# A change to a kernel

A Trainium2 kernel in raw Bass. Each change is traced through the code before it is run; then its result is given, and at the end why.

## The inputs

From the reference program:

~~~python
kernel_name = 'mk_vit_tower_d2_tok_img256_r4_3d72ec'
~~~

The reference program's inputs, by name, type and shape:

~~~text
x: float32 [64, 1, 64, 64]
L0_tok_W: float32 [64, 64]
L0_tok_b: float32 [64]
L0_attn_w_qkv: float32 [64, 192]
L0_attn_b_qkv: float32 [192]
L0_attn_w_proj: float32 [64, 64]
L0_attn_b_proj: float32 [64]
L0_attn_rel_pos_bias: float32 [8, 127]
L0_ffn_W_gat: float32 [64, 16]
L0_ffn_att_src: float32 [4, 4]
L0_ffn_att_dst: float32 [4, 4]
L0_ffn_b_gat: float32 [16]
L0_ffn_ln_gamma: float32 [16]
L0_ffn_ln_beta: float32 [16]
L0_ffn_W1: float32 [4, 64, 128]
L0_ffn_b1: float32 [4, 128]
L0_ffn_W2: float32 [4, 128, 64]
L0_ffn_b2: float32 [4, 64]
L0_ffn_edge_index: int32 [2, 262144]
L1_attn_Wq: float32 [64, 64]
L1_attn_bq: float32 [64]
L1_attn_Wk: float32 [64, 64]
L1_attn_bk: float32 [64]
L1_attn_Wv: float32 [64, 64]
L1_attn_bv: float32 [64]
L1_attn_Wl: float32 [64, 64]
L1_attn_bl: float32 [64]
L1_attn_gamma: float32 [64]
L1_attn_beta: float32 [64]
L1_ffn_gamma: float32 [64]
L1_ffn_beta: float32 [64]
L1_ffn_Wr: float32 [64, 8]
L1_ffn_br: float32 [8]
L1_ffn_W1: float32 [8, 64, 128]
L1_ffn_b1: float32 [8, 128]
L1_ffn_W2: float32 [8, 128, 64]
L1_ffn_b2: float32 [8, 64]
~~~

## The kernel

This version passes the check below. Parts that the changes do not touch are left out, as marked.

~~~python
import itertools
import math
from contextlib import ExitStack
import concourse.bass as bass
from concourse import mybir
F32 = mybir.dt.float32
BF16 = mybir.dt.bfloat16
F16 = mybir.dt.float16
I32 = mybir.dt.int32
ALU = mybir.AluOpType
ACT = mybir.ActivationFunctionType
AX = mybir.AxisListType
P = 128
D = 64
IMG = 64
WIN = 64
M = IMG * WIN
TILES = M // P
HD = 8
NH = D // HD
# ... lines 21 to 79 left out
class Memory:
# ... lines 81 to 84 left out
    def ps(self, name, shape, dt=F32):
        return self.ctx.enter_context(self.nc.psum_tensor(name, shape, dt))
    def sem(self, name):
        return self.ctx.enter_context(self.nc.semaphore(name))
class Stage:
    cooling = []
    def __init__(self, mem):
        self.nc, self.ctx, self.signals = mem.nc, ExitStack(), []
        m = Memory(mem.nc, self.ctx)
        self.sb, self.ps = m.sb, m.ps
# ... lines 95 to 112 left out
def allocate_constants(mem, a, k):
# ... lines 114 to 117 left out
    k.relbias = mem.sb("relbias", [P, NH, WIN])
# ... lines 119 to 129 left out
    k.wl1 = mem.sb("attn1_w", [P, 4, D])
# ... lines 131 to 141 left out
    def everywhere(v, n):
        return bass.AP(v.tensor, 0, [[0, P], [1, n]])
# ... lines 144 to 173 left out
    for n, (w, b) in enumerate((("Wq", "bq"), ("Wk", "bk"), ("Wv", "bv"), ("Wl", "bl"))):
        loads += [(k.wl1[0:D, n, :], a[f"L1_attn_{w}"]), (k.wl1[D:D + 1, n, :], row(a[f"L1_attn_{b}"]))]
    return loads
def tokenize(nc, mem, a, k, h, xT_all, edges, lists, loads):
# ... lines 178 to 182 left out
    pT = [mem.ps(f"patchT_ps{b}", [D, 8, P]) for b in range(2)]
    ph = [mem.ps(f"token_ps{b}", [P, 8, D]) for b in range(2)]
    weight_rows, weight_ps = mem.sb("wtok_rows", [D, D]), mem.ps("wtok_ps", [D, D])
    bias_rows, bias_ps = mem.sb("bias_rows", [WIN, NH, WIN]), mem.ps("bias_ps", [P, NH, WIN])
    reverse = mem.sb("reverse", [WIN, 2, WIN])
# ... lines 188 to 191 left out
        mem.sem(x) for x in ("constants_filled", "weights_padded", "xT_padded", "constants_selected",
                             "headmask_made", "patch_ones"))
    weight_turned, weight_ready, bias_turned, folds = (
        mem.sem(x) for x in ("wtok_turned", "wtok_ready", "window_bias_turned", "folds_made"))
    cut, turned, copied, mapped, saved = (
        mem.sem(f"patch_{x}") for x in ("cut", "turned", "copied", "mapped", "saved"))
    with nc.Block() as block:
        @block.sync
        def _(sp):
# ... lines 201 to 206 left out
            sp.dma_start(bias_rows[:], bass.AP(a["L0_attn_rel_pos_bias"].tensor, 0,
                                               [[1, WIN], [2 * WIN - 1, NH], [1, WIN]])).then_inc(bias_loaded, 16)
# ... lines 209 to 214 left out
        def _(pool):
# ... lines 216 to 219 left out
            pool.memset(k.wl1[:], 0.0).then_inc(padded, 1)
# ... lines 221 to 224 left out
            pool.affine_select(reverse[:], reverse[:], [[0, 2], [1, WIN]], ALU.not_equal, 1.0,
                               base=1 - WIN, channel_multiplier=1).then_inc(selected, 1)
# ... lines 227 to 307 left out
def normalize(nc, mem, k, h, xn, xT, call, projections, weight=None, out=None, affine=None,
              beside=None, halves=None, offset=None, idle=None, residual=False):
# ... lines 310 to 429 left out
def window_attention(nc, mem, k, xT, h, edges, lists):
    qk = [mem.sb(f"wa_qk{b}", [P, 2, WIN]) for b in range(2)]
    kbd = [mem.sb(f"wa_kbd{b}", [P, NH // 2, WIN]) for b in range(2)]
    mask = mem.sb("wa_headmask", [P, NH // 2])
    vbd = [mem.sb(f"wa_vbd{b}", [P, 2, NH // 2, 2, HD + 1]) for b in range(2)]
    sc = [mem.sb(f"wa_scores{b}", [P, NH, WIN]) for b in range(2)]
    pr = [mem.sb(f"wa_probs{b}", [P, NH, WIN]) for b in range(2)]
# ... lines 437 to 440 left out
    oT = [mem.sb(f"wa_oT{b}", [D + 1, P]) for b in range(2)]
    qkv_ps = [mem.ps("wa_qkv_ps", [P, 512])] * 2
    edges.stage(mem)
    s_ps = mem.ps("wa_s_ps", [P, 2, 2, NH // 2, WIN])[:, :, 0]
    t_ps = [mem.ps(f"wa_t_ps{b}", [P, NH // 2, P]) for b in range(2)]
    o_ps = [mem.ps(f"wa_o_ps{b}", [P, 512]) for b in range(2)]
# ... lines 447 to 454 left out
    with nc.Block() as block:
# ... lines 456 to 459 left out
        def _(pool):
            def keys(c, b, first):
# ... lines 462 to 464 left out
                pool.tensor_tensor(kbd[b][:], bc_at(qk[b][:, 1, :], 1, NH // 2),
                                   bc(mask[:], WIN), ALU.mult).then_inc(kbd_ready, 1)
# ... lines 467 to 473 left out
        def _(pe):
            def qkv(c, b, first):
# ... lines 476 to 479 left out
                for r in range(2):
                    half = xT[:, c * P + r * WIN:c * P + (r + 1) * WIN]
                    for j in range(2):
                        pe.matmul(qkv_ps[b][r * D:(r + 1) * D, j * WIN:(j + 1) * WIN],
                                  k.wqkv[:, j * D:(j + 1) * D], half)
                for r in range(2):
                    window = xT[:, c * P + r * WIN:c * P + (r + 1) * WIN]
                    for t in range(2):
                        out = qkv_ps[b][t * WIN:(t + 1) * WIN, 2 * D + r * (D // 2):2 * D + (r + 1) * (D // 2)]
# ... lines 489 to 491 left out
            def scores(c, b, first):
# ... lines 493 to 497 left out
                for g in range(2):
                    for r in range(2):
                        dims = slice(r * D + g * D // 2, r * D + (g + 1) * D // 2)
                        ins = pe.matmul(s_ps[r * WIN:(r + 1) * WIN, g], qk[b][dims, 0, :], kbd[b][dims])
# ... lines 502 to 512 left out
            def values(c, b, first):
# ... lines 514 to 517 left out
                for r in range(2):
                    for g in range(NH // 2):
                        ins = pe.matmul(o_ps[b][r * WIN:(r + 1) * WIN, OW * g:OW * (g + 1)],
                                        prT[b][:, g, r * WIN:(r + 1) * WIN], vbd[b][:, r, g])
# ... lines 522 to 526 left out
            def project(c, b):
                pe.wait_ge(oT_ready, c + 1)
                pe.matmul(o_ps[b][:, 256:256 + D], oT[b][:], k.wproj[:]).then_inc(proj_done, 1)
# ... lines 530 to 555 left out
        def _(act):
            act.wait_ge(zeroed, 2)
            def queries(c, b, first):
# ... lines 559 to 561 left out
                act.activation(qk[b][:].rearrange("d j s -> d (j s)"), qkv_ps[b][:, 0:2 * WIN],
                               ACT.Copy).then_inc(qk_ready, 1)
            def values(c, b, first):
# ... lines 565 to 567 left out
                for t in range(2):
                    half = slice(t * WIN, (t + 1) * WIN)
# ... lines 570 to 583 left out
            def outT(c, b):
                act.wait_ge(o_turned, c + 1)
                act.activation(oT[b][0:D, :], o_ps[b][0:D, 128:256], ACT.Copy).then_inc(oT_ready, 1)
# ... lines 587 to 609 left out
        def _(dve):
            def bias(c, b, first):
# ... lines 612 to 614 left out
                dve.scalar_tensor_tensor(sc[b][:].rearrange("p (g h) j -> p g (h j)", g=2),
                                         s_ps.rearrange("p g h j -> p g (h j)"), -float(HD) ** -0.5,
# ... lines 617 to 629 left out
            def add(c, b):
                dve.wait_ge(proj_done, c + 1)
                dve.tensor_tensor(h[:, bass.ds(c, 1), :].rearrange("p a d -> p (a d)"),
                                  h[:, bass.ds(c, 1), :].rearrange("p a d -> p (a d)"),
# ... lines 634 to 639 left out
            for b in range(2):
                for x in range(2):
                    dve.memset(vbd[b][x * WIN:(x + 1) * WIN, :, :, x, HD:HD + 1], 1.0).then_inc(ones, 1)
                dve.memset(oT[b][D:D + 1, :], 1.0).then_inc(ones, 1)
# ... lines 644 to 658 left out
class EdgeLists:
# ... lines 660 to 672 left out
        self.counts, self.before = mem.sb("found_counts", [P, TILES]), mem.sb("found_before", [P, TILES])
# ... lines 674 to 697 left out
    def stage(self, mem):
        self.bank = mem.ps("edge_bank", [P, 512])
# ... lines 700 to 931 left out
    def reduce_counts(self, pool):
        pool.wait_ge(self.counted, 1)
        pool.partition_all_reduce(self.top[:, 0:1], self.stat[:, 0:1], P, bass.bass_isa.ReduceOp.max)\
            .then_inc(self.reduced, 1)
    def find_more(self, dve):
# ... lines 937 to 946 left out
        with dve.Fori(0, trips) as i:
# ... lines 948 to 952 left out
            dve.tensor_copy(self.more[:, bass.ts(i, 8)], eight).then_inc(self.found_more, 1)
            dve.wait_ge(self.found_more, 3 * i + 3)
def graph_router(nc, mem, a, k, hg, edges, lists, xT, ys, gates, h):
# ... lines 956 to 971 left out
        mem.sem(x) for x in ("src_rows_ready", "dst_rows_ready", "src_max_ready", "src_top_ready", "dst_table_ready",
                             "nobody_ready"))
    src_stored, last_loaded, dst_stored = (
        mem.sem(x) for x in ("src_rows_stored", "last_row_loaded", "dst_rows_stored"))
    self_shift, last_shift, self_exp, last_exp = (
        mem.sem(x) for x in ("self_shifted", "last_shifted", "self_exp", "last_exp"))
    sview = srow[:, :, W:NSRC]
    dview, mview = drow[:, :, 0:GH], drow[:, :, GH:NDST]
    acc = mem.ps("edge_acc", [P, 2, 512])
# ... lines 981 to 1021 left out
    both = [loop.ps(f"edge_both{b}", [P, 512]) for b in range(2)]
# ... lines 1023 to 1036 left out
    h_ps = [loop.ps(f"moe0_h_ps{b}", [P, 512]) for b in range(2)]
    y_ps, yT_ps = loop.ps("moe0_y_ps", [P, 512]), loop.ps("moe0_yT_ps", [P, 4, P])
# ... lines 1039 to 1045 left out
    h_done, gelu_done, y_done, y_saved, y_turned, rows_saved = (mem.sem("moe0_" + x) for x in (
        "h_done", "gelu_done", "y_done", "y_saved", "y_turned", "rows_saved"))
# ... lines 1048 to 1060 left out
    with nc.Block() as block:
        @block.vector
        def _(dve):
# ... lines 1064 to 1122 left out
            def more_keys(i, ahead):
# ... lines 1124 to 1126 left out
                entries = edges.more[:, bass.ds(GX * i + GX, GX)] if ahead else edges.more[:, 0:GX]
# ... lines 1128 to 1281 left out
            for turn, (q, bank) in enumerate(((0, h_ps[0]), (2, y_ps), (1, h_ps[1]))):
# ... lines 1283 to 1288 left out
        def _(pool):
            def gather(c):
# ... lines 1291 to 1293 left out
                for j in range(RCH):
                    x = RCH * c + j
                    pool.indirect_dma_start(gs[b][:, j, :], None, srow_dram,
                                            bass.IndirectOffsetOnAxis(edges.src_index[:, x:x + 1], axis=0))\
                        .then_inc(gathered[b], 16)
            pool.wait_ge(max_ready, 1)
            pool.partition_all_reduce(top[:], mx[:], P, bass.bass_isa.ReduceOp.max).then_inc(top_ready, 1)
            pool.wait_ge(src_stored, 32)
            for c in range(RCHUNKS):
# ... lines 1303 to 1305 left out
                if c == MIDDLE:
# ... lines 1307 to 1309 left out
                    with pool.Fori(0, trips) as i:
                        pool.wait_ge(more_keyed, 2 * i + 2)
                        pool.sem_inc(k.pool_passed, 1)
                        for j in range(GX):
                            pool.indirect_dma_start(xgs[:, j, :], None, srow_dram,
                                                    bass.IndirectOffsetOnAxis(xsi[:, j:j + 1], axis=0))\
                                .then_inc(more_src, 16)
                            pool.indirect_dma_start(xgd[:, j, :], None, drow_dram,
                                                    bass.IndirectOffsetOnAxis(xdi[:, j:j + 1], axis=0))\
                                .then_inc(more_dst, 16)
        @block.sync
        def _(sp):
            def load_lo(c):
                if c > 1:
                    sp.wait_ge(dst_done, c - 1)
                sp.dma_start(lo_row[c % 2][:], bass.AP(edges.lo_dram.tensor, c * RCH * P, [[0, P], [1, RCH * P]]))\
# ... lines 1326 to 1331 left out
            sp.dma_start(last[:], bass.AP(srow_dram.tensor, (M - 1) * NSRC, [[0, P], [1, NSRC]]))\
# ... lines 1333 to 1342 left out
        def _(act):
            def gelu(u):
                act.wait_ge(h_done, u + 1)
                if u > 1:
                    act.wait_ge(y_done, u // 2)
                act.activation(hs[u % 2], h_ps[u % 2][:], ACT.Gelu).then_inc(gelu_done, 1)
            def save(c):
                act.wait_ge(y_done, c + 1)
                if c > 1:
                    act.wait_ge(y_turned, c - 1)
                act.activation(y[c % 2][:], y_ps[:], ACT.Identity, bias=k.b2_0[:, c % 2:c % 2 + 1])\
                   .then_inc(y_saved, 1)
# ... lines 1355 to 1419 left out
        def _(pe):
# ... lines 1421 to 1459 left out
            def output(c):
                pe.wait_ge(gelu_done, 2 * c + 2)
                if c > 0:
                    pe.wait_ge(y_saved, c)
                for r in range(2):
                    ins = pe.matmul(y_ps[r * D:(r + 1) * D, :], w2[:, 2 * (c % 2) + r, :], hs[r])
                ins.then_inc(y_done, 1)
            def turn(c):
                pe.wait_ge(y_saved, c + 1)
# ... lines 1469 to 1526 left out
            sum_quarter(2, y_ps)
# ... lines 1528 to 1532 left out
    def __init__(self, mem, lower, E, scores, gates, name, shared=False):
# ... lines 1534 to 1574 left out
def experts(nc, mem, k, x2, logits, gates, h, out):
# ... lines 1576 to 1588 left out
    h_ps = [mem.ps(f"moe1_h_ps{b}", [P, 2, 512]) for b in range(2)]
    y_ps = [mem.ps(f"moe1_y_ps{b}", [P, 512]) for b in range(2)]
    G_ps, small_ps = mem.ps("moe1_G_ps", [P, 512]), mem.ps("moe1_small_ps", [P, 512])
    g_ps, f_ps = small_ps[0:4 * R, 0:2 * P].rearrange("r (s q) -> r s q", s=2), small_ps[:, 2 * P:4 * P]
    (cleared, picked, pick_ready, split, g_turned, gT_ready, spread, G_ready, h_done, gelu_done, y_done, weighted,
     added, folded, summed) = (mem.sem("moe1_" + x) for x in (
         "cleared", "picked", "pick_ready", "split", "g_turned", "gT_ready", "spread", "G_ready", "h_done",
         "gelu_done", "y_done", "weighted", "added", "folded", "summed"))
    stored = mem.sem("output_stored")
    with nc.Block() as block:
        @block.tensor
        def _(pe):
# ... lines 1601 to 1608 left out
            def output(u):
# ... lines 1610 to 1612 left out
                for a in range(2):
                    ins = pe.matmul(y_ps[u % 2][a * D:(a + 1) * D, :], w2[:, u % E, :], hs[u % 2][:, a])
                ins.then_inc(y_done, 1)
# ... lines 1616 to 1661 left out
        def _(act):
            def gelu(u):
                act.wait_ge(h_done, u + 1)
                if u > 1:
                    act.wait_ge(y_done, u - 1)
# ... lines 1667 to 1690 left out
                elif e == E - 2 and i + 1 < UNITS // E:
                    turned(i + 1)
                gate(u)
        @block.vector
        def _(dve):
            def weigh(u):
                e = u % E
                dve.wait_ge(y_done, u + 1)
                dve.wait_ge(G_ready, u + 1)
                if u > 1:
                    dve.wait_ge(added, u - 1)
                dve.scalar_tensor_tensor(tmp[u % 2][:], y_ps[u % 2][:], k.b2_cols[:, e:e + 1], G[u % 2][:], ALU.add,
                                         ALU.mult).then_inc(weighted, 1)
            def total(v):
                dve.wait_ge(folded, v + 1)
                tiles = h[:, 4 * v:4 * v + 4, :].rearrange("p t d -> p (t d)")
                dve.tensor_tensor(tiles, tiles, f_ps, ALU.add).then_inc(summed, 1)
            def form_gates(i):
                tiles = slice(8 * i, 8 * i + 8)
                yield from top.choose(dve, tiles)
                source = gates[:, tiles]
                for j in range(3):
                    dve.tensor_copy(part[j][:, tiles], source).then_inc(split, 1)
                    dve.wait_ge(split, 8 * i + 3 * j + 1)
                    dve.tensor_copy(parts[:, tiles, j, :], part[j][:, tiles]).then_inc(split, 1)
                    if j < 2:
                        dve.tensor_tensor(rest[:, tiles], source, part[j][:, tiles], ALU.subtract).then_inc(split, 1)
                        source = rest[:, tiles]
                    dve.wait_ge(split, 8 * i + min(3 * j + 3, 8))
                    if j == 0:
                        yield
            top.shift(dve)
            for _ in form_gates(0):
                pass
            for u in range(UNITS):
                i, e = divmod(u, E)
                weigh(u)
                if e == 0 and i + 1 < UNITS // E:
                    ahead = form_gates(i + 1)
                if i + 1 < UNITS // E:
                    next(ahead, None)
                if i > 0 and e in (3, 5):
                    total(2 * i - 2 + (e == 5))
            total(2 * (UNITS // E) - 2)
            total(2 * (UNITS // E) - 1)
        @block.gpsimd
        def _(pool):
            pool.memset(pick_small[:], 0.0).then_inc(cleared, 1)
            pool.wait_ge(cleared, 1)
            for j in range(3):
                pool.affine_select(pick_small[:], pick_small[:], [[-1, E], [-2 * R, 2], [-R, 2]], ALU.not_equal, 1.0,
                                   base=-j * E, channel_multiplier=1).then_inc(picked, 1)
                pool.wait_ge(picked, j + 1)
            for u in range(UNITS):
                i, e = divmod(u, E)
                pool.wait_ge(weighted, u + 1)
                if e == 0:
                    if i > 1:
                        pool.wait_ge(folded, 2 * i - 2)
                    pool.tensor_copy(acc[i % 2][:], tmp[u % 2][:]).then_inc(added, 1)
                else:
                    pool.wait_ge(added, u)
                    pool.tensor_tensor(acc[i % 2][:], acc[i % 2][:], tmp[u % 2][:], ALU.add).then_inc(added, 1)
        @block.sync
        def _(sp):
            tokens = out.rearrange("(t r) s d -> (r s) t d", r=2)
            for i in range(4):
                sp.wait_ge(summed, 2 * i + 2)
                tiles = slice(i * TILES // 4, (i + 1) * TILES // 4)
                sp.dma_start(tokens[:, tiles, :], h[:, tiles, :]).then_inc(stored, 16)
            sp.wait_ge(stored, 64)
def image_attention(nc, mem, k, xT, yT, stats):
    xs = [mem.sb(f"ia_x{b}", [P, 4, 2, WIN]) for b in range(2)]
    qk = [mem.sb(f"ia_qk{b}", [P, 2, 4, WIN]) for b in range(2)]
    v = [mem.sb(f"ia_v{b}", [WIN, 8, D]) for b in range(2)]
    sc = [mem.sb(f"ia_scores{b}", [P, 4, WIN]) for b in range(2)]
    ex = [mem.sb(f"ia_exp{b}", [P, 4, WIN]) for b in range(2)]
    pr = [mem.sb(f"ia_probs{b}", [P, 4, WIN]) for b in range(2)]
    prT = [mem.sb(f"ia_probsT{b}", [WIN, 4, P]) for b in range(2)]
    oT = [mem.sb(f"ia_oT{b}", [P, 512]) for b in range(2)]
# ... lines 1771 to 1777 stand in the diff
             "y_saved", "counted", "ones", "xs_zeroed", "oT_zeroed")
    (x_ready, qk_done, v_done, qk_ready, v_ready, scores_done, max_done, shifted, exp_done, sum_done, rsum_done,
     probs_done, turned, probsT_ready, o_done, oT_ready, y_done, y_saved, counted, ones, xs_zeroed, oT_zeroed) = (
         mem.sem("ia_" + x) for x in names)
    n = 8
    def steps(eng, step):
        step(0, 0, True)
        step(1, 1, True)
        with eng.Fori(1, n // 2 - 1) as i:
            for b in range(2):
                step(2 * i + b, b, False)
        step(n - 2, 0, False)
        step(n - 1, 1, False)
    def has(c, more):
        return not isinstance(c, int) or c + more < n
    with nc.Block() as block:
        @block.gpsimd
        def _(pool):
# ... lines 1796 to 1801 stand in the diff
                pool.wait_ge(rsum_done, c + 1)
                if not first:
                    pool.wait_ge(turned, c - 1)
                pool.tensor_tensor(pr[b][:], ex[b][:], bc(rs[b][:], WIN), ALU.mult).then_inc(probs_done, 1)
            def step(c, b, first):
                if has(c, 2):
                    take(c + 2, b, False)
                if has(c, 1):
                    normal(c + 1, 1 - b, isinstance(c, int) and c == 0)
            for b in range(2):
                pool.memset(xs[b][D:P], 0.0).then_inc(xs_zeroed, 1)
            pool.wait_ge(xs_zeroed, 2)
            take(0, 0, True)
            take(1, 1, True)
            normal(0, 0, True)
            steps(pool, step)
        @block.tensor
        def _(pe):
            def queries(c, b, first):
                pe.wait_ge(x_ready, c + 1)
                if not first:
                    pe.wait_ge(oT_ready, c - 1)
                pe.sem_inc(k.pe_passed, 1)
                for j in range(2):
                    for r in range(2):
                        out = qk_ps[b][r * D:(r + 1) * D, j * 256:(j + 1) * 256]
                        ins = pe.matmul(out.rearrange("d (a s) -> d a s", a=4), k.wl1[:, j, :], xs[b][:, :, r, :])
# ... lines 1829 to 1835 stand in the diff
                ins.then_inc(v_done, 1)
            def scores(c, b, first):
                pe.wait_ge(qk_ready, c + 1)
                if not first:
                    pe.wait_ge(shifted, c - 1)
                pe.sem_inc(k.pe_passed, 1)
                for p in range(2):
                    for r in range(2):
                        half = slice(r * D, (r + 1) * D)
                        pe.matmul(s_ps[b][half, p, :], qk[b][half, 0, p, :], qk[b][half, 1, p, :])
            def more_scores(b):
                for p in range(2, 4):
                    for r in range(2):
                        half = slice(r * D, (r + 1) * D)
                        ins = pe.matmul(s_ps[b][half, p, :], qk[b][half, 0, p, :], qk[b][half, 1, p, :])
                ins.then_inc(scores_done, 1)
            def turn(c, b, first):
                pe.wait_ge(probs_done, c + 1)
                if not first:
                    pe.wait_ge(probsT_ready, c - 1)
                pe.sem_inc(k.pe_passed, 1)
                for p in range(4):
                    ins = pe.transpose(t_ps[b][:, p, :], pr[b][:, p, :], k.ident[:])
                ins.then_inc(turned, 1)
            def values_out(c, b):
                pe.wait_ge(probsT_ready, c + 1)
                pe.wait_ge(v_ready, c + 1)
                pe.sem_inc(k.pe_passed, 1)
                for w in range(8):
                    ins = pe.matmul(qk_ps[b][0:D, w * WIN:(w + 1) * WIN], v[b][:, w, :],
                                    prT[b][:, w // 2, w % 2 * WIN:(w % 2 + 1) * WIN])
# ... lines 1867 to 1874 stand in the diff
                    scores(c + 1, 1 - b, isinstance(c, int) and c == 0)
# ... lines 1876 to 1885 stand in the diff
                values_in(b, b, True)
                if b == 0:
                    scores(0, 0, True)
                    more_scores(0)
            steps(pe, step)
        @block.scalar
        def _(act):
            def queries(c, b, first):
                act.wait_ge(qk_done, c + 1)
                if not first:
                    act.wait_ge(scores_done, c - 1)
                act.activation(qk[b][:].rearrange("d j a s -> d (j a s)"), qk_ps[b][:], ACT.Copy)\
                   .then_inc(qk_ready, 1)
            def values_in(c, b, first):
                act.wait_ge(v_done, c + 1)
                if not first:
                    act.wait_ge(o_done, c - 1)
                act.activation(v[b][:].rearrange("s w d -> s (w d)"), v_ps[b][:], ACT.Copy).then_inc(v_ready, 1)
            def exps(c, b, first):
                act.wait_ge(shifted, c + 1)
                if not first:
                    act.wait_ge(probs_done, c - 1)
                act.activation(ex[b][:], sc[b][:], ACT.Exp, scale=1.0 / D).then_inc(exp_done, 1)
            def turn(c, b, first):
                act.wait_ge(turned, c + 1)
                if not first:
                    act.wait_ge(o_done, c - 1)
                act.activation(prT[b][:], t_ps[b][:], ACT.Copy).then_inc(probsT_ready, 1)
            def output(c, b, first):
                act.wait_ge(o_done, c + 1)
                if not first:
                    act.wait_ge(y_done, c - 1)
                act.activation(oT[b][0:D, :], qk_ps[b][0:D, :], ACT.Copy).then_inc(oT_ready, 1)
            def step(c, b, first):
                turn(c, b, first)
                output(c, b, first)
# ... lines 1922 to 1929 stand in the diff
            exps(0, 0, True)
            values_in(1, 1, True)
            steps(act, step)
        @block.vector
        def _(dve):
            for b in range(2):
                dve.memset(oT[b][D:P, :], 0.0).then_inc(oT_zeroed, 1)
            dve.wait_ge(oT_zeroed, 2)
            for b in range(2):
                dve.memset(oT[b][D:D + 1, :], 1.0).then_inc(ones, 1)
            def shift(c, b, first):
                dve.wait_ge(scores_done, c + 1)
                dve.tensor_reduce(mx[b][:], s_ps[b][:], AX.X, ALU.max).then_inc(max_done, 1)
                dve.wait_ge(max_done, c + 1)
                if not first:
                    dve.wait_ge(exp_done, c - 1)
                dve.tensor_tensor(sc[b][:], s_ps[b][:], bc(mx[b][:], WIN), ALU.subtract).then_inc(shifted, 1)
            def sums(c, b, first):
                dve.wait_ge(exp_done, c + 1)
                dve.tensor_reduce(sm[b][:], ex[b][:], AX.X, ALU.add).then_inc(sum_done, 1)
                dve.wait_ge(sum_done, c + 1)
                if not first:
                    dve.wait_ge(probs_done, c - 1)
# ... lines 1953 to 1959 stand in the diff
                    sums(c + 1, 1 - b, isinstance(c, int) and c == 0)
                save(c, b)
                dve.wait_ge(y_saved, c + 1)
                dve.bn_stats(stats[:, bass.ts(c, 6)], yT[:, bass.ts(c, 512)]).then_inc(counted, 1)
            shift(0, 0, True)
            sums(0, 0, True)
            steps(dve, step)
def batch_norm_add(nc, mem, k, xT, yT, stats, h):
    mv = mem.sb("bn_mv", [D, 4])
    z = [mem.sb(f"bn_z{b}", [D, 512]) for b in range(2)]
    r = [mem.sb(f"bn_r{b}", [D, 512]) for b in range(2)]
    t_ps = [mem.ps(f"bn_ps{b}", [P, 4, D]) for b in range(2)]
    step, var_ready, std_ready, scaled, relued, turned, added = (
        mem.sem("bn_" + x) for x in ("step", "var_ready", "std_ready", "scaled", "relued", "turned", "added"))
    n = 8
    with nc.Block() as block:
        @block.vector
        def _(dve):
            dve.bn_aggr(mv[:, 0:2], stats[:]).then_inc(var_ready, 1)
            dve.wait_ge(std_ready, 1)
            dve.reciprocal(mv[:, 3:4], mv[:, 2:3]).then_inc(step, 1)
            dve.wait_ge(step, 1)
            dve.tensor_tensor(mv[:, 3:4], mv[:, 3:4], k.bn[:, 0:1], ALU.mult).then_inc(step, 1)
            dve.wait_ge(step, 2)
            def scale(c, b, first):
                if not first:
                    dve.wait_ge(relued, c - 1)
                dve.tensor_scalar(z[b][:], yT[:, bass.ts(c, 512)], mv[:, 0:1], mv[:, 3:4], ALU.subtract,
                                  ALU.mult).then_inc(scaled, 1)
            def add(c, b):
                dve.wait_ge(turned, c + 1)
                dve.tensor_tensor(h[:, bass.ts(c, 4), :], h[:, bass.ts(c, 4), :], t_ps[b][:], ALU.add)\
                   .then_inc(added, 1)
            scale(0, 0, True)
            scale(1, 1, True)
            scale(2, 0, False)
            scale(3, 1, False)
            with dve.Fori(1, n // 2 - 1) as i:
                for b in range(2):
                    add(2 * i + b - 2, b)
                    scale(2 * i + b + 2, b, False)
            for c in (n - 2, n - 1):
                add(c - 2, c % 2)
            for c in (n - 2, n - 1):
                add(c, c % 2)
        @block.scalar
        def _(act):
            act.wait_ge(var_ready, 1)
            act.activation(mv[:, 2:3], mv[:, 1:2], ACT.Sqrt, bias=k.eps[0:D, 0:1]).then_inc(std_ready, 1)
            def relu(c, b, first):
                act.wait_ge(scaled, c + 1)
                if not first:
                    act.wait_ge(turned, c - 1)
                act.activation(r[b][:], z[b][:], ACT.Relu, bias=k.bn[:, 1:2]).then_inc(relued, 1)
            twice(act, n, relu)
        @block.tensor
        def _(pe):
            def turn(c, b, first):
                pe.wait_ge(relued, c + 1)
                if not first:
                    pe.wait_ge(added, c - 1)
                pe.sem_inc(k.pe_passed, 1)
                for t in range(4):
                    ins = pe.transpose(t_ps[b][:, t, :], r[b][:, t * P:(t + 1) * P], k.ident[0:D, 0:D])
                ins.then_inc(turned, 1)
            twice(pe, n, turn)
class Names:
    pass
def program(nc, a, out):
    Stage.cooling = []
    with ExitStack() as ctx:
        mem = Memory(nc, ctx)
        k = Names()
        h = mem.sb("h", [P, TILES, D])
        xn = mem.sb("xn", [P, TILES, D])
        xT_padded = mem.sb("xT", [P, M])
        xT = xT_padded[0:D + 1, :]
        k.big = mem.sb("squares", [P, TILES, D])
        k.ln_s = mem.sb("ln_stats", [P, 5, TILES])
        k.ln_xs = [mem.sb(f"ln_xs{b}", [P, 4, D]) for b in range(2)]
# ... lines 2040 to 2049 left out
        def norm(name, **kw):
            with stage() as m:
                if "halves" in kw:
                    k.ln_pT = [m.ps(f"{name}_pT{b}", [P, 256]) for b in range(2)]
                    k.ln_pj = [m.ps(f"{name}_pj{b}", [P, 2, 512]) for b in range(2)]
                else:
                    k.ln_pT = [m.ps(f"{name}_pT{b}", [D, 512]) for b in range(2)]
                    k.ln_pj = [m.ps(f"{name}_pj{b}", [P, 4, GH * GE]) for b in range(2)]
                idle = m.ps(f"{name}_idle", [P, 512]) if "weight" in kw else None
# ... lines 2059 to 2082 left out
        with stage() as m:
            yT = m.sb("yT", [D, M])
            stats = m.sb("bn_stats", [D, 8 * 6])
            with stage() as m2:
                image_attention(nc, m2, k, xT, yT, stats)
            with stage() as m2:
                batch_norm_add(nc, m2, k, xT, yT, stats, h)
# ... lines 2090 to 2099 left out
def kernel(**inputs):
# ... lines 2101 to 2109 left out
    out = nc.dram_tensor("out_h", (IMG, WIN, D), F32, kind="ExternalOutput").ap()
    program(nc, args, out)
    return run_bass_kernel_spmd(nc, [arrays], core_ids=[0]).results[0]["out_h"]
~~~

## The check

Each version is built for the chip and then run in the instruction-level simulator with its race detector on. The run must end, and the outputs must be finite and agree with the reference within bounds. A version can fail by a data race, a semaphore race, a deadlock, NaN or inf, wrong values, a read of memory that it has not written, or a refusal by the build. The simulator fills memory that was never written with NaN and refuses most reads of bytes that still belong to an earlier tile. The race detector takes semaphore waits and drains, with what follows from them, as order. Queue order serves between TensorE's matmuls and transposes, except in the row-tile case below; on another engine it does not order a compute instruction's write after an earlier compute instruction's read, whatever the distance. It also counts as data races, when nothing orders them, two engines on one PSUM bank and 32-partition quadrant, reads included; two matmuls from different row tiles of one tiling mode into one bank and quadrant; and two Pool instructions in which different Q7 cores both read or both write the same 16 partitions, the cores being counted from each operand's start partition. A wait on an engine's compute instruction covers its earlier compute instructions. Most reads of SBUF or PSUM bytes last written under another tensor's name are refused, padding included.

## Change 1, to the kernel above

~~~diff
--- before.py
+++ after.py
@@ -1771,7 +1771,9 @@
     mx, sm, rs = ([mem.sb(f"ia_{x}{b}", [P, 4]) for b in range(2)] for x in ("max", "sum", "rsum"))
     qk_ps = [mem.ps(f"ia_qk_ps{b}", [P, 512]) for b in range(2)]
     v_ps = [mem.ps(f"ia_v_ps{b}", [D, 512]) for b in range(2)]
-    s_ps = [mem.ps(f"ia_s_ps{b}", [P, 4, WIN]) for b in range(2)]
+    s_both = mem.ps("ia_s_ps", [P, 2, 4, WIN])
+    s_ps = [s_both[:, b] for b in range(2)]
+    y_ps = mem.ps("ia_y_ps", [D, 512])
     t_ps = [mem.ps(f"ia_t_ps{b}", [WIN, 4, P]) for b in range(2)]
     names = ("x_ready", "qk_done", "v_done", "qk_ready", "v_ready", "scores_done", "max_done", "shifted", "exp_done",
              "sum_done", "rsum_done", "probs_done", "turned", "probsT_ready", "o_done", "oT_ready", "y_done",
@@ -1796,6 +1798,7 @@
             def take(c, b, first):
                 if not first:
                     pool.wait_ge(v_done, c - 1)
+                    pool.wait_ge(qk_done, c - 1)
                 pool.tensor_copy(xs[b][0:D + 1].rearrange("d a r s -> d (a r s)"), xT[:, bass.ts(c, 512)])\
                     .then_inc(x_ready, 1)
             def normal(c, b, first):
@@ -1829,7 +1832,8 @@
                 ins.then_inc(qk_done, 1)
             def values_in(c, b, first):
                 if not first:
-                    pe.wait_ge(y_saved, c - 1)
+                    pe.wait_ge(v_ready, c - 1)
+                    pe.wait_ge(x_ready, c + 1)
                     pe.sem_inc(k.pe_passed, 1)
                 for w in range(8):
                     ins = pe.matmul(v_ps[b][:, w * D:(w + 1) * D], xs[b][:, w // 2, w % 2, :], k.wl1[:, 2, :])
@@ -1867,8 +1871,10 @@
                 ins.then_inc(o_done, 1)
             def project(c, b):
                 pe.wait_ge(oT_ready, c + 1)
+                if not isinstance(c, int) or c > 0:
+                    pe.wait_ge(y_saved, c)
                 pe.sem_inc(k.pe_passed, 1)
-                pe.matmul(v_ps[b][:], k.wl1[:, 3, :], oT[b][:]).then_inc(y_done, 1)
+                pe.matmul(y_ps[:], k.wl1[:, 3, :], oT[b][:]).then_inc(y_done, 1)
             def step(c, b, first):
                 turn(c, b, first)
                 if has(c, 1):
@@ -1876,10 +1882,11 @@
                 values_out(c, b)
                 if has(c, 1):
                     more_scores(1 - b)
+                if has(c, 2):
+                    values_in(c + 2, b, False)
                 project(c, b)
                 if has(c, 2):
                     queries(c + 2, b, False)
-                    values_in(c + 2, b, False)
             pe.wait_ge(ones, 2)
             for b in range(2):
                 queries(b, b, True)
@@ -1922,8 +1929,8 @@
                 if has(c, 1):
                     exps(c + 1, 1 - b, isinstance(c, int) and c == 0)
                 if has(c, 2):
+                    values_in(c + 2, b, False)
                     queries(c + 2, b, False)
-                    values_in(c + 2, b, False)
             queries(0, 0, True)
             values_in(0, 0, True)
             queries(1, 1, True)
@@ -1953,7 +1960,7 @@
                 dve.reciprocal(rs[b][:], sm[b][:]).then_inc(rsum_done, 1)
             def save(c, b):
                 dve.wait_ge(y_done, c + 1)
-                dve.tensor_copy(yT[:, bass.ts(c, 512)], v_ps[b][:]).then_inc(y_saved, 1)
+                dve.tensor_copy(yT[:, bass.ts(c, 512)], y_ps[:]).then_inc(y_saved, 1)
             def step(c, b, first):
                 if has(c, 1):
                     shift(c + 1, 1 - b, isinstance(c, int) and c == 0)
~~~

### Trace

1. The hunks in order.
 - PSUM: `ia_s_ps0/1` become one tensor `ia_s_ps` `[P, 2, 4, WIN]` with views `s_both[:, b]`; a new `ia_y_ps` `[D, 512]` is added.
 - Pool `take`: an extra wait on `qk_done`.
 - PE `values_in`: the wait on `y_saved` becomes waits on `v_ready` and `x_ready`.
 - PE `project`: waits on `y_saved` for c > 0 and writes `y_ps` instead of `v_ps[b]`.
 - PE `step`: `values_in(c + 2)` moves ahead of `project(c)`; `queries(c + 2)` is now last.
 - ACT `step`: `values_in` and `queries` swap.
 - DVE `save`: reads `y_ps`.

2. PSUM space. `qk_ps` takes 2 x 2048 bytes, `v_ps` 2 x 2048, `s_both` 2*4*64*4 = 2048, `y_ps` 2048 and `t_ps` 2 x 4*128*4 = 2 x 2048. The sum is 16384 bytes, 8 banks, which is all of PSUM. Could a longer-lived PSUM tensor push it over? `experts` allocates `h_ps` 2 x 4096, `y_ps` 2 x 2048, `G_ps` 2048 and `small_ps` 2048, also 16384, in the same program, so nothing program-wide holds PSUM. The stage around `image_attention` adds only `yT` and `bn_stats`, both SBUF. Each tensor is a whole bank, so no matmul straddles a bank whether or not the allocator pads.

3. View legality. `s_ps[b][half, p, :]` now indexes an access pattern rather than a tensor. The window kernel does the same with `wa_s_ps`, sliced `[:, :, 0]` and then `s_ps[r * WIN:(r + 1) * WIN, g]`. `[:]` gives `[P, 4, WIN]` as before. DVE reads one PSUM input, plus `mx` from SBUF.

4. Bank sharing of the two score buffers. Can PE write `s_ps[1 - b]` while DVE reads `s_ps[b]`? The Trainium skill's PSUM page says two engines on the same bank and quadrant collide whatever the columns. The printed wait on `shifted` in a non-first `scores(c + 1)` is `shifted >= c`, which by itself covers shift(c-1), not shift(c). But PE runs `turn(c)` first, with `pe.wait_ge(probs_done, c + 1)`. That count comes from `normal(c)`, which waits `rsum_done >= c + 1`, whose `sums(c)` follows `shift(c)` on DVE and waits `exp_done >= c + 1`, and that in turn waits `shifted >= c + 1`.
 - First trip: `scores(0)` in the prologue; `turn(0)` needs probs_done 1, so shift(0) is done; then scores(1) writes.
 - Middle, c = 4: `turn(4)` needs probs_done 5, hence shifted 5; then scores(5).
 - Last, c = 6: probs_done 7, shifted 7, then scores(7). Step 7 writes no scores.
 In the other direction, shift(c+1) waits `scores_done >= c + 2`, incremented by the last of `more_scores`. PE's next write to the bank, scores(c+2), stands behind `turn(c + 1)`. The bank alternates strictly.

5. Row tiles and written bits in that bank. r = 0 uses rows 0-63 into partitions 0-63, r = 1 rows 64-127 into 64-127. Different row tiles thus never share a quadrant, for either b. Every output is a single matmul, so clearing bits in the bank loses no partial sum. All 4 columns blocks and both halves of a view are written before DVE reads it.

6. `take(c)` overwrites `xs[b]`, read by queries(c-2) and values_in(c-2). Since the order on PE is now values, then queries, `v_done` alone would leave queries(c-2) uncovered. The added `pool.wait_ge(qk_done, c - 1)` names exactly the (c-1)th `qk_done`, that of queries(c-2). For c = 2 both counts are 1, supplied by the prologue. Both reads are ordered.

7. `values_in(c)` on PE, non-first. It now precedes `queries(c)`, so it can no longer lean on the x_ready wait there; `pe.wait_ge(x_ready, c + 1)` supplies it. The write to `v_ps[b]` must follow ACT's copy of c-2: `v_ready >= c - 1` is that copy. Is a DVE read of `v_ps` left? `save` now reads `y_ps`, so dropping `y_saved` here removes no needed order. The first two calls follow `queries(b, b, True)`, which waits x_ready.

8. `project(c)` and the single `y_ps`. Write after read: `save(c - 1)` is the c-th `y_saved`, and PE waits `y_saved >= c`. At c = 0 there is nothing to wait for; c = 1 waits 1; inside the loop c is 2..5, not an int, so the wait is always emitted; c = 7 waits 7. Read after write: `dve.wait_ge(y_done, c + 1)`. The matmul covers all of `[D, 512]`, under the name `ia_y_ps`. `oT[b]` is still guarded by ACT's `y_done >= c - 1`.

9. ACT swap. `values_in(c + 2)` waits v_done c+3 and o_done c+1, so `v[b]` is free. `queries(c + 2)` waits qk_done c+3 and scores_done c+1, so `qk[b]` is free. PE's `queries(c + 2)` into `qk_ps[b]` waits oT_ready c+1, after `output(c)` has read it.

10. Deadlock, taking step c.
 - PE values_in(c+2) needs x_ready c+3: Pool take(c+2) needs v_done and qk_done c+1, both made by PE in step c-2 or the prologue. v_ready c+1 was already met in `values_out(c)`.
 - ACT: turn(c), output(c) (o_done c+1, before project), exps(c+1) (shifted c+2, from scores_done c+2, before project), values_in(c+2) (before project), queries(c+2) (PE after project).
 - PE project(c) needs oT_ready c+1, given by `output(c)`, and y_saved c. DVE gives the latter in step c-1 after shift(c) and sums(c), both already implied by `turn(c)`, and after y_done c, from project(c-1). No arrow returns to project(c).
 - PE queries(c+2) then needs x_ready c+3 and oT_ready c+1, both available.
 With the old ACT order, queries before values would not match PE's new order; the swap matches. For c = 6 and 7 `has(c, 2)` is false on all engines. Every count reaches 8.

11. Semaphore order. `qk_done`, `v_ready`, `x_ready` and `y_saved` each have one incrementing engine and rise by one; no clear is added. The extra waiting engines bring no new increment. `pe_passed` receives as many increments as before, and each new wait stands ahead of its `sem_inc`.

12. Lines 95 to 112, the body of `Stage`, are not printed; the verdict does not lean on them beyond the size argument of step 2.

13. Weighing: no fault is found. The riskiest new access is the scores write into the bank shared by both buffers while DVE may be reducing; `pe.wait_ge(probs_done, c + 1)` in `turn`, ahead of `scores(c + 1)`, closes it through `rsum_done` and `shifted`. Next comes `xs[b]` being refilled, closed by the `qk_done` wait. The version is expected to pass.

Verdict before the run: it passes the check (chance of passing: 91 in 100).

### Result

The version passed the check. It also gave the right result on a Trainium2 chip.

## Why change 1 passed

A near version failed with a data race:

~~~text
RaceCondition: Single-core race (core 0)
READ(ia_x0) without proper synchronization with prior op WRITE(ia_x0) which is Pool instruction #283, but this READ is only synchronized with Pool instructions through #282.
Prior Instruction I-6896 :  PL TensorCopy wait:S[ia_v_done]>=1 out=[dt.float32@ia_x0_set:[[512, 65], [1, 512]]] in=[dt.float32@xT_set+1024:[[4096, 65], [1, 512]]]  update:S[ia_x_ready]++1
Current Instruction I-7014 :  PE Matmult out=[dt.float32@ia_v_ps0_set:[[512, 64], [1, 64]]] in=[dt.float32@attn1_w_set+128:[[256, 128], [1, 64]], dt.float32@ia_x0_set:[[512, 128], [1, 64]]] start_tensor_calc=True stop_tensor_calc=True tile_size=(128, 64) tile_position=(0, 0) 
~~~

From that version to this one:

~~~diff
--- before.py
+++ after.py
@@ -1799,4 +1799,5 @@
                 if not first:
                     pool.wait_ge(v_done, c - 1)
+                    pool.wait_ge(qk_done, c - 1)
                 pool.tensor_copy(xs[b][0:D + 1].rearrange("d a r s -> d (a r s)"), xT[:, bass.ts(c, 512)])\
                     .then_inc(x_ready, 1)
@@ -1833,4 +1834,5 @@
                 if not first:
                     pe.wait_ge(v_ready, c - 1)
+                    pe.wait_ge(x_ready, c + 1)
                     pe.sem_inc(k.pe_passed, 1)
                 for w in range(8):
~~~

The easiest place to break was `values_in(c + 2)` on PE. The change moves it ahead of `project(c)` and so ahead of `queries(c + 2)`, whose `pe.wait_ge(x_ready, c + 1)` used to cover its reads of `xs[b]`. This version repeats that wait inside `values_in`.

The near version lacked it, and the message names the pair: I-6896, Pool's copy into `ia_x0` with `S[ia_v_done]>=1`, which is `take(2)`, and I-7014, the matmul from `ia_x0` into `ia_v_ps0`, which is `values_in(2)`. PE was ordered only through Pool #282, likely `normal(0)`, through the `probs_done` wait in `turn(0)`. `take(2)` is the next Pool instruction, #283. The deciding rule comes from the code and the message: an engine's read of another engine's compute write needs order that reaches that write, such as a wait on the writer itself or on a later compute instruction of the writer's engine.

The other differing line, `pool.wait_ge(qk_done, c - 1)`, is not in the message. It also looks redundant (not run alone): before `take(c)`, Pool's `normal(c - 2)` waits on `rsum_done`, which follows `scores_done` of c-2 and hence `queries(c - 2)` on PE.

The shared score bank holds because `pe.wait_ge(probs_done, c + 1)` in `turn(c)` implies `shift(c)` has finished before `scores(c + 1)` writes. The skill's PSUM page makes bank and quadrant the unit.

The trace in hindsight. The forecast was right. Step 7 decided it: it notes that `values_in` can no longer lean on the wait in `queries` and names the `x_ready` line that the near run lacked. Step 4 correctly closes the shared bank.

Step 6 is false in "`v_done` alone would leave queries(c-2) uncovered" as a general statement. For c = 2 and 3 the prologue issues `queries` before `values_in`, so `v_done` covers both. For c = 4 to 7 the `rsum_done` wait in the earlier `normal(c - 2)` already covers the read.

Step 12 marks `Stage` as left out. The pass settles the doubt about PSUM space in step 2 and the view indexing in step 3.

To carry over. When a consumer is moved ahead of a sibling on the same engine, check which of the sibling's waits it had relied on and whether its own waits now reach the producer's exact instruction, not just the one before it.
